# A change to a kernel

A Trainium2 kernel in Tile. Each change is traced through the code before it is run; then its result is given, and at the end why.

## The inputs

From the reference program:

~~~python
kernel_name = 'mk_prb_d4_jaxref_r8_529f4b'
~~~

The reference program's inputs, by name, type and shape:

~~~text
L0_attn_x: float32 [2, 1024, 128]
L0_attn_Wq: float32 [8, 128, 128]
L0_attn_bq: float32 [8, 128]
L0_attn_Wk: float32 [8, 128, 128]
L0_attn_bk: float32 [8, 128]
L0_attn_Wv: float32 [8, 128, 128]
L0_attn_bv: float32 [8, 128]
L0_attn_Wo: float32 [8, 128, 128]
L0_attn_bo: float32 [8, 128]
L0_attn_ln1_s: float32 [8, 128]
L0_attn_ln1_b: float32 [8, 128]
L0_attn_Wf1: float32 [8, 128, 512]
L0_attn_bf1: float32 [8, 512]
L0_attn_Wf2: float32 [8, 512, 128]
L0_attn_bf2: float32 [8, 128]
L0_attn_ln2_s: float32 [8, 128]
L0_attn_ln2_b: float32 [8, 128]
L0_ffn_in_proj_w: float32 [384, 128]
L0_ffn_in_proj_b: float32 [384]
L0_ffn_out_proj_w: float32 [128, 128]
L0_ffn_out_proj_b: float32 [128]
L0_ffn_ln1_g: float32 [128]
L0_ffn_ln1_b: float32 [128]
L0_ffn_ln2_g: float32 [128]
L0_ffn_ln2_b: float32 [128]
L0_ffn_w_group: float32 [128, 4]
L0_ffn_b_group: float32 [4]
L0_ffn_w_expert: float32 [4, 128, 2]
L0_ffn_b_expert: float32 [4, 2]
L0_ffn_w1: float32 [8, 128, 256]
L0_ffn_b1: float32 [8, 256]
L0_ffn_w2: float32 [8, 256, 128]
L0_ffn_b2: float32 [8, 128]
L1_attn_Wq: float32 [128, 128]
L1_attn_Wk: float32 [128, 128]
L1_attn_Wv: float32 [128, 128]
L1_attn_Wf: float32 [128, 256]
L1_attn_g_norm_w: float32 [32]
L1_attn_Wo: float32 [128, 128]
L1_ffn_gate_w: float32 [8, 128]
L1_ffn_W1: float32 [8, 128, 128]
L1_ffn_b1: float32 [8, 128]
L1_ffn_W2: float32 [8, 128, 128]
L1_ffn_b2: float32 [8, 128]
L2_attn_W_in: float32 [128, 512]
L2_attn_conv_w: float32 [256, 1, 4]
L2_attn_conv_b: float32 [256]
L2_attn_W_x: float32 [256, 33]
L2_attn_W_dt: float32 [1, 256]
L2_attn_b_dt: float32 [256]
L2_attn_A_log: float32 [256, 16]
L2_attn_D_param: float32 [256]
L2_attn_W_out: float32 [256, 128]
L2_ffn_gate_w: float32 [14, 128]
L2_ffn_w1: float32 [14, 128, 256]
L2_ffn_b1: float32 [14, 256]
L2_ffn_w2: float32 [14, 256, 128]
L2_ffn_b2: float32 [14, 128]
L3_attn_Wq: float32 [128, 128]
L3_attn_bq: float32 [128]
L3_attn_Wk: float32 [128, 128]
L3_attn_bk: float32 [128]
L3_attn_Wv: float32 [128, 128]
L3_attn_bv: float32 [128]
L3_attn_Wo: float32 [128, 128]
L3_attn_bo: float32 [128]
L3_ffn_w_gate: float32 [352, 128]
L3_ffn_w_up: float32 [352, 128]
L3_ffn_w_down: float32 [128, 352]
~~~

## The kernel

This version passes the check below. Parts that the changes do not touch are left out, as marked.

~~~python
import math
from contextlib import ExitStack
import concourse.bass as bass
import concourse.tile as tile
from concourse import mybir
from concourse._compat import with_exitstack
from concourse.masks import make_identity
F32 = mybir.dt.float32
BF16 = mybir.dt.bfloat16
I32 = mybir.dt.int32
AF = mybir.ActivationFunctionType
ALU = mybir.AluOpType
AX = mybir.AxisListType
PSUM = bass.MemoryType.PSUM
P = 128
B = 2
S = 1024
T = B * S
D = 128
NT = T // P
NTB = S // P
CH = 512
# ... lines 23 to 25 left out
L0_NHEAD = 16
L0_E, L0_EF = 8, 256
L1_H, L1_K, L1_M = 4, 32, 64
# ... lines 29 to 35 left out
def mm(c, out, lhsT, rhs, start=True, stop=True):
    c.nc.tensor.matmul(out, lhsT, rhs, start=start, stop=stop)
def mm_wide(c, out, lhsT, rhs, start=True, stop=True):
    n = rhs.shape[-1]
    for o in range(0, n, CH):
        e = min(n, o + CH)
        mm(c, out[:, o:e], lhsT, rhs[:, o:e], start, stop)
def tt(c, out, a, b, op):
    c.nc.vector.tensor_tensor(out, a, b, op)
def bcast_last(ap, n):
    shape = list(ap.shape)
    return ap.unsqueeze(len(shape)).to_broadcast(shape + [n])
# ... lines 48 to 75 stand in the diff
        ("ln2_s", "L0_attn_ln2_s", 8), ("ln2_b", "L0_attn_ln2_b", 8), ("bf1", "L0_attn_bf1", 32),
        ("m_ln1_g", "L0_ffn_ln1_g", 1), ("m_ln1_b", "L0_ffn_ln1_b", 1), ("m_ln2_g", "L0_ffn_ln2_g", 1),
        ("m_ln2_b", "L0_ffn_ln2_b", 1), ("m_ob", "L0_ffn_out_proj_b", 1),
        ("l3_bq", "L3_attn_bq", 1), ("l3_bk", "L3_attn_bk", 1),
# ... lines 80 to 115 stand in the diff
    mm_wide(c, xc, c.cen_w, r)
    sq = sb.tile([P, n], F32, tag=tags[0], name=f"{tag}_sq")
    nc.scalar.activation(sq, xc, AF.Square)
    var = ps.tile([P, n], F32, tag="mm", name=f"{tag}_var")
    mm_wide(c, var, c.mean_w, sq)
    fac = sb.tile([P, n], F32, tag=tags[1], name=f"{tag}_fac")
    nc.scalar.activation(fac, var, AF.Ln, bias=c.eps[eps])
    nc.scalar.activation(fac, fac, AF.Exp, scale=-0.5)
    if g is None:
        tt(c, out, fac, xc, ALU.mult)
        return
    nc.vector.scalar_tensor_tensor(out, xc, g, fac, ALU.mult, ALU.mult)
    nc.vector.tensor_scalar(out, out, b, None, ALU.add)
def layernorm_all(c, x, out, eps, name):
    tc = c.tc
# ... lines 131 to 150 stand in the diff
        pt = ps.tile([E, CH], F32, tag=tag, name=f"{name}_t{q}")
        for j in range(4):
            c.nc.tensor.transpose(pt[:, j * P : (j + 1) * P], rows[:, 4 * q + j, :], c.ident)
        c.nc.vector.tensor_copy(out[:, q * CH : (q + 1) * CH], pt)
def softmax_last(c, sb, x, name):
    nc = c.nc
    _, A, E = x.shape
    m = sb.tile([P, A], F32, tag=f"{name}_m", name=f"{name}_m")
    nc.vector.tensor_reduce(m, x, AX.X, ALU.max)
    tt(c, x, x, bcast_last(m, E), ALU.subtract)
    nc.scalar.activation(x, x, AF.Exp)
# ... lines 162 to 164 left out
    tt(c, x, x, bcast_last(s, E), ALU.mult)
def first_max(c, sb, x, name):
    nc = c.nc
    _, A, E = x.shape
# ... lines 169 to 171 left out
    tt(c, oh, x, bcast_last(m, E), ALU.is_equal)
# ... lines 173 to 175 left out
    tt(c, oh, oh, bcast_last(first, E), ALU.is_equal)
    return m, oh
def router_logits(c, ps, xT, wr, n, name):
    lg = ps.tile([P, NT, n], F32, tag="lg", name=f"{name}_lg")
    for t in range(NT):
        mm(c, lg[:, t, :], xT[:, t * P : (t + 1) * P], wr)
    return lg
def top_two(c, sb, p, name):
    _, A, E = p.shape
    m1, oh1 = first_max(c, sb, p, f"{name}_1")
    rest = sb.tile([P, A, E], F32, tag=f"{name}_rest", name=f"{name}_rest")
    c.nc.vector.scalar_tensor_tensor(rest, oh1, -4.0, p, ALU.mult, ALU.add)
    m2, oh2 = first_max(c, sb, rest, f"{name}_2")
    return m1, oh1, m2, oh2
def experts(c, sb, ps, acc, xT, w1, w2, b1, combT, F, func, name, after_tiles):
    nc = c.nc
    E, nf = w1.shape[0], F // P
    for e in range(E):
# ... lines 194 to 197 left out
        for ch in range(NCH):
            cs = slice(ch * CH, (ch + 1) * CH)
            wb = ps.tile([P, CH], F32, tag="wb", name=f"{name}_wb_{e}_{ch}")
            mm(c, wb, c.sel[:E, e, :], combT[:, cs])
            for f in range(nf):
                hp = ps.tile([P, CH], F32, tag="hp", name=f"{name}_hp_{e}_{ch}_{f}")
                mm(c, hp, w1t[:, f * P : (f + 1) * P], xT[:, cs])
                h = sb.tile([P, CH], F32, tag="h", name=f"{name}_h_{e}_{ch}_{f}", bufs=3)
                nc.scalar.activation(h, hp, func, bias=b1[:, e * nf + f : e * nf + f + 1])
                tt(c, h, h, wb, ALU.mult)
# ... lines 208 to 218 stand in the diff
def l0_mha(c, w, xT, xnT, r):
    nc, tc = c.nc, c.tc
    HG, HD, NP, NR = 4, 8, 3, 75
    NG = L0_NHEAD // HG
    HT = NTB // 2
    LEAD = 24
    scale = 1.0 / math.sqrt(D // L0_NHEAD)
    with ExitStack() as es:
        wp = es.enter_context(tc.tile_pool(name="mha_w", bufs=1))
        wk = es.enter_context(tc.tile_pool(name="mha_wk", bufs=2))
# ... lines 229 to 240 stand in the diff
            nc.gpsimd.memset(t[:, :, :, HD : HD + 1], 1.0)
            va.append(t)
        qst, kst = [], []
# ... lines 244 to 308 stand in the diff
        def defer(step, fn):
            later.setdefault(step, []).append(fn)
# ... lines 311 to 329 stand in the diff
            mx = maxes[0]
            sc = ps.tile([P, S], F32, tag="mm", name=f"sc{m}")
            mm_wide(c, sc, qst[s % 3][0:72, i, t * P : (t + 1) * P], kst[s % 3][0:72, i, :])
            nc.vector.tensor_reduce(mx[:, t % HT, i : i + 1], sc, AX.X, ALU.max)
            if n % 16 == 15:
                defer(m + 3, lambda: put_max(mx, s, n // 16))
        def put_max(mx, s, h):
            m3 = wk.tile([P, HT, NP, HG], BF16, tag="m3", name=f"m3_{s}_{h}")
            rest = wk.tile([P, HT, HG], F32, tag="mrest", name=f"mrest{s}_{h}")
            nc.vector.tensor_scalar(m3[:, :, 0, :], mx, -1.0, None, ALU.mult)
            nc.vector.scalar_tensor_tensor(rest, mx, -1.0, m3[:, :, 0, :], ALU.mult, ALU.subtract)
            nc.vector.tensor_copy(m3[:, :, 1, :], rest)
            tt(c, m3[:, :, 2, :], rest, m3[:, :, 1, :], ALU.subtract)
            pm = ps.tile([NP * HG, CH], BF16, tag="mm", name=f"pm{s}_{h}")
            for t in range(HT):
                nc.tensor.transpose(pm[:, t * P : (t + 1) * P], m3[:, t].rearrange("p l i -> p (l i)"), ident_b)
            mt = wk.tile([NP * HG, CH], BF16, tag="mt", name=f"mt{s}_{h}")
            nc.scalar.copy(mt, pm)
            for l in range(NP):
# ... lines 349 to 361 stand in the diff
            sums = ps.tile([16, CH], F32, tag="mm", name=f"sums{tag}")
            for g in range(NG):
                mm(c, sums, sums_sel[:, g, :], osb[:, g, cs], g == 0, g == NG - 1)
            rec = wk.tile([16, CH], F32, tag="rec", name=f"rec{tag}")
            nc.scalar.copy(rec, sums)
            flat = wk.tile([P, CH // 8], F32, tag="rflat", name=f"rflat{tag}")
            nc.sync.dma_start(flat, rec.rearrange("h (c x) -> h c x", c=8))
            nc.vector.reciprocal(flat, flat)
            rec2 = wk.tile([16, CH], F32, tag="rec2", name=f"rec2{tag}")
            nc.sync.dma_start(rec2.rearrange("h (c x) -> h c x", c=8), flat)
            def scale_up():
                for g in range(0, NG, 2):
                    rb = ps.tile([P, 2, CH], F32, tag="mm", name=f"rb{tag}_{g}")
                    for k in range(2):
                        mm(c, rb[:, k, :], sums_back[:, g + k].rearrange("p i j -> p (i j)"), rec2)
                    tt(c, osb[:, g : g + 2, cs], osb[:, g : g + 2, cs], rb, ALU.mult)
                defer(step + 10, project)
            def project():
                po = ps.tile([P, CH], F32, tag="mm", name=f"po{tag}")
                for g in range(NG):
                    mm(c, po, woT[:, g, :], osb[:, g, cs], g == 0, g == NG - 1)
# ... lines 383 to 392 stand in the diff
                n = m - LEAD
                if n >= 0:
                    s, k = divmod(n, 32)
                    b, g = divmod(s, NG)
                    h, k = divmod(k, 16)
                    tp, i = divmod(k, HG)
                    cs = slice(h * CH, (h + 1) * CH)
                    if i == 0:
                        exs = []
                        if n % 128 == 0:
                            osb = wk.tile([P, NG, S], F32, tag="osb", name=f"osb{b}", bufs=1)
                    st = ps.tile([P, 2 * CH], F32, tag="mm", name=f"st{n}")
                    for k in range(2):
                        t = 2 * tp + k
                        mm(c, st[:, k * CH : (k + 1) * CH], kst[s % 3][:, i, t * P : (t + 1) * P], qst[s % 3][:, i, cs])
                    ex = wk.tile([P, 2 * CH], F32, tag="ex", name=f"ex{n}", bufs=8)
                    nc.scalar.activation(ex, st, AF.Exp)
                    exs.append(ex)
# ... lines 411 to 423 stand in the diff
def l0_route(c, w, xT, combT):
    nc, tc = c.nc, c.tc
    G, EP = 4, 2
    with tc.tile_pool(name="r0", bufs=1) as sb, tc.tile_pool(name="r0_ps", bufs=1, space=PSUM) as ps:
        wr = sb.tile([P, G + G * EP], F32, tag="wr", name="wr")
        with nc.allow_non_contiguous_dma(reason="a small weight"):
# ... lines 430 to 434 left out
        nc.sync.dma_start(br[:, 0:G], w["L0_ffn_b_group"].partition_broadcast(P))
        nc.sync.dma_start(br[:, G:], w["L0_ffn_b_expert"].rearrange("g e -> (g e)").partition_broadcast(P))
        lg = router_logits(c, ps, xT, wr, G + G * EP, "r0")
        gp = sb.tile([P, NT, G], F32, tag="gp", name="gp")
        tt(c, gp, lg[:, :, 0:G], bcast_mid(br[:, 0:G], NT), ALU.add)
        ep = sb.tile([P, NT, G * EP], F32, tag="ep", name="ep")
        tt(c, ep, lg[:, :, G:], bcast_mid(br[:, G:], NT), ALU.add)
# ... lines 442 to 444 left out
        tmp = sb.tile([P, NT, G * EP], F32, tag="tmp", name="tmp")
        tt(c, tmp.rearrange("p t (g e) -> p (t g) e", e=EP), ep.rearrange("p t (g e) -> p (t g) e", e=EP),
           bcast_last(g_oh.rearrange("p t g -> p (t g)"), EP), ALU.mult)
        esel = sb.tile([P, NT, EP], F32, tag="esel", name="esel")
# ... lines 449 to 451 left out
        tt(c, g_oh, g_oh, bcast_last(g_prob, G), ALU.mult)
        comb = sb.tile([P, NT, G * EP], F32, tag="comb", name="comb")
        cv = comb.rearrange("p t (g e) -> p t g e", e=EP)
        for e in range(EP):
            tt(c, cv[:, :, :, e], g_oh, e_oh[:, :, e : e + 1].to_broadcast([P, NT, G]), ALU.mult)
        transpose_cols(c, ps, combT, comb, "r0")
def l0_moe(c, w, x1, r):
    nc, tc = c.nc, c.tc
    with tc.tile_pool(name="m0", bufs=1) as sb:
# ... lines 461 to 464 left out
        with tc.tile_pool(name="m0_acc", bufs=1, space=PSUM) as pa, tc.tile_pool(name="m0_ps", bufs=2, space=PSUM) as ps:
# ... lines 466 to 468 left out
            def end(ch):
                cs = slice(ch * CH, (ch + 1) * CH)
                mm(c, acc[ch], c.ident, x1[:, cs], False, True)
                nc.vector.tensor_copy(r[:, cs], acc[ch])
            experts(c, sb, ps, acc, x1, w["L0_ffn_w1"], w["L0_ffn_w2"], c.cols["l0_b1"], combT, L0_EF, AF.Relu, "m0", end)
def l0_attn(c, w, xnT, xT):
    nc, tc = c.nc, c.tc
    with tc.tile_pool(name="a0_w", bufs=2) as wp, tc.tile_pool(name="a0", bufs=2) as sb, tc.tile_pool(
        name="a0_y", bufs=2
    ) as yp, tc.tile_pool(name="a0_ps", bufs=4, space=PSUM) as ps:
        y = [xnT[:, b * S : (b + 1) * S] for b in range(B)]
        NF = L0_F // P
        for l in range(L0_LAYERS):
            wqkvo = wp.tile([P, 4, D], F32, tag="wqkvo", name=f"wqkvo{l}")
            for n, key in enumerate(("Wq", "Wk", "Wv", "Wo")):
                nc.sync.dma_start(wqkvo[:, n, :], w[f"L0_attn_{key}"][l])
# ... lines 485 to 488 left out
            def col(key, l=l):
                return c.cols[key][:, l : l + 1]
            def elu1(pq, bias, out, ksum, tag):
                e = sb.tile([P, S], F32, tag="e", name=f"a0_e{tag}")
                nc.scalar.activation(e, pq, AF.Exp, bias=bias)
# ... lines 494 to 498 left out
            for b in range(B):
                tag = f"{l}_{b}"
                pk = ps.tile([P, S], F32, tag="mm", name=f"a0_pk{tag}")
# ... lines 502 to 505 left out
                pv = ps.tile([P, S], F32, tag="mm", name=f"a0_pv{tag}")
                mm_wide(c, pv, wqkvo[:, 2, :], y[b])
                kv = sb.tile([P, 1], F32, tag="kv", name=f"a0_kv{tag}")
                nc.vector.scalar_tensor_tensor(K, pv, col("bv"), K, ALU.add, ALU.mult, accum_out=kv)
                pq = ps.tile([P, S], F32, tag="mm", name=f"a0_pq{tag}")
# ... lines 511 to 521 left out
                pb = ps.tile([P, 1], F32, tag="mm", name=f"a0_pb{tag}")
# ... lines 523 to 530 left out
                pa = ps.tile([P, S], F32, tag="mm", name=f"a0_pa{l}_{b}")
# ... lines 532 to 542 left out
                    ph = ps.tile([P, S], F32, tag="mm", name=f"a0_ph{l}_{b}_{f}")
# ... lines 544 to 547 left out
                pf = ps.tile([P, S], F32, tag="mm", name=f"a0_pf{l}_{b}")
# ... lines 549 to 556 left out
        for b in range(B):
            xb = xT[:, b * S : (b + 1) * S]
            tt(c, xb, xb, y[b], ALU.add)
def layer0(c, w, xT, xnT):
    tc = c.tc
    with tc.tile_pool(name="l0", bufs=1) as sb:
# ... lines 563 to 565 left out
        cols = c.cols
        with tc.tile_pool(name="n0a_sb", bufs=2) as s2, tc.tile_pool(name="n0a_ps", bufs=3, space=PSUM) as ps:
            for b in range(B):
                bs = slice(b * S, (b + 1) * S)
                layernorm(c, s2, ps, r[:, bs], x1[:, bs], S, 1e-5, cols["m_ln1_g"], cols["m_ln1_b"], tag=f"n0a{b}")
        l0_moe(c, w, x1, r)
        with tc.tile_pool(name="n0b_sb", bufs=2) as s2, tc.tile_pool(name="n0b_ps", bufs=3, space=PSUM) as ps:
            for b in range(B):
                bs = slice(b * S, (b + 1) * S)
# ... lines 575 to 577 left out
def l1_gsa_scan(c, w, xnT, oT):
    nc, tc = c.nc, c.tc
    HP = L1_H // 2
    with ExitStack() as es:
        wp = es.enter_context(tc.tile_pool(name="g_w", bufs=1))
        sb = es.enter_context(tc.tile_pool(name="g_sb", bufs=1))
        wk = es.enter_context(tc.tile_pool(name="g_wk", bufs=2))
        ps = es.enter_context(tc.tile_pool(name="g_ps", bufs=2, space=PSUM))
        pa = es.enter_context(tc.tile_pool(name="g_pa", bufs=1, space=PSUM))
        wqkv = wp.tile([P, 3, D], F32, tag="wqkv", name="l1_wqkv")
        for n, key in enumerate(("Wq", "Wk", "Wv")):
# ... lines 589 to 592 left out
        for hp in range(HP):
            rows = slice(64 * hp, 64 * hp + 64)
# ... lines 595 to 606 left out
        for b in range(B):
            xb = xnT[:, b * S : (b + 1) * S]
# ... lines 609 to 611 left out
            for n, dst in enumerate((qT, kT, vT)):
                pq = ps.tile([P, S], F32, tag="bc", name=f"l1_pq{b}_{n}")
# ... lines 614 to 629 left out
            for hp in range(HP):
                rows = slice(64 * hp, 64 * hp + 64)
# ... lines 632 to 659 left out
                for v in range(L1_K):
                    tag = f"{b}_{hp}_{v}"
                    vb = fanned(vT, v, f"l1_vb{tag}")
# ... lines 663 to 671 left out
            sq = sb.tile([P, S], F32, tag="pT", name=f"l1_sq{b}")
# ... lines 673 to 679 left out
            ex = sb.tile([P, NTB, L1_H, L1_K], F32, tag="pr_t", name=f"l1_ex{b}")
# ... lines 681 to 687 left out
def l1_gsa(c, w, xnT, oT):
    nc, tc = c.nc, c.tc
    HM = L1_H * L1_M
    HF = P // 2
    with ExitStack() as es:
        wp = es.enter_context(tc.tile_pool(name="g_w", bufs=1))
        sb = es.enter_context(tc.tile_pool(name="g_sb", bufs=1))
        wk = es.enter_context(tc.tile_pool(name="g_wk", bufs=2))
# ... lines 696 to 729 left out
        with tc.tile_pool(name="g_ps0", bufs=4, space=PSUM) as ps:
# ... lines 731 to 735 left out
                    pq = ps.tile([P, S], F32, tag="mm", name=f"l1_pq{b}_{n}")
# ... lines 737 to 742 left out
                    pk = ps.tile([P, 4, 2, D], F32, tag="mm", name=f"l1_pk{b}_{g}")
# ... lines 744 to 753 left out
                    pz = ps.tile([P, S], F32, tag="mm", name=f"l1_pz{b}_{a}")
# ... lines 755 to 776 left out
            pc = ps.tile([1, 1], F32, tag="mm", name="l1_pc")
# ... lines 778 to 780 left out
        with tc.tile_pool(name="g_ps", bufs=1, space=PSUM) as ps:
# ... lines 782 to 792 left out
                    at = wk.tile([P, L1_H, P], F32, tag="at", name=f"l1_at{tag}")
# ... lines 794 to 819 left out
                    pp = ps.tile([P, 2, P], F32, tag="pp", name=f"l1_pp{tag}")
                    for a in range(2):
                        nc.tensor.transpose(pp[:, a, :], pf[:, a * P : (a + 1) * P], c.ident)
                    pt = wk.tile([P, 2, P], F32, tag="pt", name=f"l1_pt{tag}")
# ... lines 824 to 867 left out
        with tc.tile_pool(name="g_ps1", bufs=2, space=PSUM) as ps:
# ... lines 869 to 872 left out
                ms = ps.tile([P, S], F32, tag="mm", name=f"l1_ms{b}")
# ... lines 874 to 880 left out
def transposed_weight(c, sb, ps, src, name, n=1):
    nc = c.nc
    rows = src.shape[0]
    nat = sb.tile([rows, P], F32, tag=f"{name}_n", name=f"{name}_n")
    nc.sync.dma_start(nat, src)
    pt = ps.tile([P, rows], F32, tag="tw", name=f"{name}_p")
# ... lines 887 to 893 left out
    with tc.tile_pool(name="r1", bufs=1) as sb, tc.tile_pool(name="r1_ps", bufs=1, space=PSUM) as ps:
# ... lines 895 to 913 left out
def layer1(c, w, xT, xnT):
    nc, tc = c.nc, c.tc
    layernorm_all(c, xT, xnT, 1e-5, "n1")
    with tc.tile_pool(name="l1", bufs=1) as sb:
# ... lines 918 to 925 left out
        with tc.tile_pool(name="m1_acc", bufs=1, space=PSUM) as pa, tc.tile_pool(name="m1_ps", bufs=2, space=PSUM) as ps:
# ... lines 927 to 934 left out
def l2_mamba(c, w, xnT, xT):
    nc, tc = c.nc, c.tc
    NH = L2_DI // P
    with ExitStack() as es:
        wp = es.enter_context(tc.tile_pool(name="s_w", bufs=1))
        sb = es.enter_context(tc.tile_pool(name="s_sb", bufs=1))
        wk = es.enter_context(tc.tile_pool(name="s_wk", bufs=2))
        ps = es.enter_context(tc.tile_pool(name="s_ps", bufs=3, space=PSUM))
# ... lines 943 to 960 left out
        for b in range(B):
            xb = xnT[:, b * S : (b + 1) * S]
            xc = sb.tile([P, NH, S], F32, tag="xc", name=f"xc{b}")
            zs = sb.tile([P, NH, S], F32, tag="zs", name=f"zs{b}")
            for a in range(NH):
                px = ps.tile([P, S], F32, tag="mm", name=f"px{b}_{a}")
                mm_wide(c, px, w_in[:, a * P : (a + 1) * P], xb)
                nc.scalar.copy(pre[:, a, PAD:], px)
                pz = ps.tile([P, S], F32, tag="mm", name=f"pz{b}_{a}")
# ... lines 970 to 979 left out
                pr = ps.tile([n, S], F32, tag="mm", name=f"p{key}{b}")
# ... lines 981 to 991 left out
                pd = ps.tile([P, S], F32, tag="mm", name=f"pd{b}_{a}")
# ... lines 993 to 1005 left out
                py = pa.tile([P, S], F32, tag="py", name=f"py{b}_{a}")
# ... lines 1007 to 1010 left out
                    pb = ps.tile([P, S], F32, tag="mm", name=f"pb{tag}")
# ... lines 1012 to 1016 left out
                    pc = ps.tile([P, S], F32, tag="mm", name=f"pc{tag}")
# ... lines 1018 to 1025 left out
            po = ps.tile([P, S], F32, tag="mm", name=f"s_po{b}")
            for k in range(2):
                cs = slice(k * CH, (k + 1) * CH)
# ... lines 1029 to 1032 left out
def l2_route(c, w, xT, combT):
    nc, tc = c.nc, c.tc
    E = L2_E
    with tc.tile_pool(name="r2", bufs=1) as sb, tc.tile_pool(name="r2_ps", bufs=1, space=PSUM) as ps:
# ... lines 1037 to 1052 left out
def layer2(c, w, xT, xnT):
# ... lines 1054 to 1056 left out
    with tc.tile_pool(name="l2", bufs=1) as sb:
# ... lines 1058 to 1061 left out
        with tc.tile_pool(name="m2_acc", bufs=1, space=PSUM) as pa, tc.tile_pool(name="m2_ps", bufs=2, space=PSUM) as ps:
# ... lines 1063 to 1065 left out
            def end(ch):
                cs = slice(ch * CH, (ch + 1) * CH)
# ... lines 1068 to 1072 left out
def l3_attn(c, w, xnT, oT):
    nc, tc = c.nc, c.tc
    scale = D ** -0.5
    with ExitStack() as es:
        wp = es.enter_context(tc.tile_pool(name="t_w", bufs=1))
        sb = es.enter_context(tc.tile_pool(name="t_sb", bufs=1))
        wk = es.enter_context(tc.tile_pool(name="t_wk", bufs=2))
        wT = {}
        with tc.tile_pool(name="t_ps0", bufs=2, space=PSUM) as ps0:
# ... lines 1082 to 1090 left out
        ps = es.enter_context(tc.tile_pool(name="t_ps", bufs=2, space=PSUM))
        pt = es.enter_context(tc.tile_pool(name="t_pt", bufs=1, space=PSUM))
        po = es.enter_context(tc.tile_pool(name="t_po", bufs=2, space=PSUM))
        for b in range(B):
            xb = xnT[:, b * S : (b + 1) * S]
            qT = sb.tile([P, S], F32, tag="qT", name=f"t_q{b}")
            kT = sb.tile([P, S], F32, tag="kT", name=f"t_k{b}")
            for key, dst, bias in (("Wq", qT, "l3_bq"), ("Wk", kT, "l3_bk")):
                pq = ps.tile([P, S], F32, tag="mm", name=f"t_p{key}{b}")
# ... lines 1100 to 1102 left out
            pv = ps.tile([P, NTB, D], F32, tag="mm", name=f"t_pv{b}")
# ... lines 1104 to 1107 left out
            for t in range(NTB):
                n = (t + 1) * P
                sc = ps.tile([P, S], F32, tag="mm", name=f"t_sc{b}_{t}")
# ... lines 1111 to 1124 left out
                tp = pt.tile([P, NTB, P], F32, tag="tp", name=f"t_tp{b}_{t}")
# ... lines 1126 to 1159 left out
def layer3(c, w, xT, xnT, out):
    nc, tc = c.nc, c.tc
    layernorm_all(c, xT, xnT, 1e-5, "n3")
    I = L3_I
    NI = (I + P - 1) // P
    TG = 4
    with tc.tile_pool(name="l3", bufs=1) as sb:
# ... lines 1167 to 1173 left out
        with tc.tile_pool(name="f_ps0", bufs=2, space=PSUM) as ps:
            woT = transposed_weight(c, sb, ps, w["L3_attn_Wo"], "l3_wo")
            with tc.tile_pool(name="f_q0", bufs=1) as qp:
                wn = qp.tile([P, 2 * NI * D + I], F32, tag="wn", name="f_wn")
# ... lines 1178 to 1183 left out
                nc.sync.dma_start(wn[:, 2 * NI * D :], w["L3_ffn_w_down"])
                wq = qp.tile([P, 2 * NI * D + I], F32, tag="wq", name="f_wq")
                fp4(c, qp, wn.rearrange("p (n k) -> p n k", k=16), wq.rearrange("p (n k) -> p n k", k=16), "f_w")
                for n in range(2):
                    tp = ps.tile([P, NI * D], F32, tag="tp", name=f"f_tp{n}")
                    for i in range(NI):
                        o = (n * NI + i) * D
                        nc.tensor.transpose(tp[:, i * D : (i + 1) * D], wq[:, o : o + D], c.ident)
                    nc.vector.tensor_copy(guT[:, n, :], tp[:, :I])
                tp = ps.tile([P, NI * D], F32, tag="tp", name="f_tpd")
                for i in range(NI):
                    k = min(P, I - i * P)
                    o = 2 * NI * D + i * P
                    nc.tensor.transpose(tp[:k, i * D : (i + 1) * D], wq[:, o : o + k], c.ident)
                    nc.vector.tensor_copy(dnT[:k, i, :], tp[:k, i * D : (i + 1) * D])
            with tc.tile_pool(name="f_q1", bufs=1) as qp:
                xt = qp.tile([P, NT, D], F32, tag="xt", name="f_xt")
                for q in range(NT // 4):
                    tp = ps.tile([P, CH], F32, tag="tp", name=f"f_tx{q}")
                    for j in range(4):
                        t = 4 * q + j
                        nc.tensor.transpose(tp[:, j * P : (j + 1) * P], xnT[:, t * P : (t + 1) * P], c.ident)
                    nc.scalar.copy(xt[:, 4 * q : 4 * q + 4, :].rearrange("p t d -> p (t d)"), tp)
                xv = xt.rearrange("p t (n k) -> p (t n) k", k=16)
                fp4(c, qp, xv, xv, "f_x")
                for q in range(NT // 4):
                    tp = ps.tile([P, CH], F32, tag="tp", name=f"f_tq{q}")
                    for j in range(4):
                        nc.tensor.transpose(tp[:, j * P : (j + 1) * P], xt[:, 4 * q + j, :], c.ident)
                    nc.scalar.copy(xqT[:, q * CH : (q + 1) * CH], tp)
        ov = out.rearrange("b (t p) d -> p (b t) d", p=P)
        with tc.tile_pool(name="f", bufs=2) as fp, tc.tile_pool(name="f_ps", bufs=2, space=PSUM) as ps:
            for q in range(NT // TG):
# ... lines 1217 to 1228 left out
                for j in range(TG):
                    t = q * TG + j
                    ts = slice(t * P, (t + 1) * P)
                    tp = ps.tile([P, NI * P], F32, tag="th", name=f"f_th{t}")
                    hT = fp.tile([P, NI, P], F32, tag="hT", name=f"f_hT{t}")
                    for i in range(NI):
                        k = min(P, I - i * P)
                        nc.tensor.transpose(tp[:k, i * P : (i + 1) * P], h[:, j, i * P : i * P + k], c.ident)
                    nc.scalar.copy(hT[:, : NI - 1, :].rearrange("p i t -> p (i t)"), tp[:, : (NI - 1) * P])
                    k = I - (NI - 1) * P
                    nc.scalar.copy(hT[:k, NI - 1, :], tp[:k, (NI - 1) * P :])
                    pf = ps.tile([P, D], F32, tag="pf", name=f"f_pf{t}")
                    mm(c, pf, xT[:, ts], c.ident, True, False)
                    mm(c, pf, oT[:, ts], woT, False, False)
                    mm(c, pf, c.ones[0:1, :], bo, False, False)
# ... lines 1244 to 1246 left out
                    nc.vector.tensor_copy(ot[:, j, :], pf)
                nc.sync.dma_start(ov[:, q * TG : (q + 1) * TG, :], ot)
@with_exitstack
def four_layers(ctx: ExitStack, tc: tile.TileContext, w: dict, out: bass.AP):
    c = Ctx()
    c.nc, c.tc = tc.nc, tc
    xp = ctx.enter_context(tc.tile_pool(name="x", bufs=1))
# ... lines 1254 to 1261 stand in the diff
    layer3(c, w, xT, xnT, out)
_OUTS = [((2, 1024, 128), "float32")]
def kernel(**inputs):
    import numpy as _np
    import concourse.bacc as _bacc
    import concourse.tile as _tile
    from concourse import mybir as _mybir
# ... lines 1269 to 1271 left out
    for name, value in inputs.items():
        a = _np.ascontiguousarray(value)
        arrays[f"in_{name}_dram"] = a
        args[name] = nc.dram_tensor(f"in_{name}_dram", a.shape, _mybir.dt.from_np(a.dtype), kind="ExternalInput").ap()
    outs = []
    for i, (shape, dtype) in enumerate(_OUTS):
        dt = _mybir.dt.from_np(_np.dtype(dtype))
        outs.append(nc.dram_tensor(f"out_{i}_dram", shape, dt, kind="ExternalOutput").ap())
# ... lines 1280 to 1283 left out
~~~

## The check

Each version is built for the chip and then run in the instruction-level simulator with its race detector on. The run must end, and the outputs must be finite and agree with the reference within bounds. A version can fail by a data race, a semaphore race, a deadlock, NaN or inf, wrong values, a read of memory that it has not written, or a refusal by the build. The simulator fills memory that was never written with NaN and refuses most reads of bytes that still belong to an earlier tile. Tile gives a tile its slot at its first write; tiles of one tag take their slots in the order in which the code first writes them, while other ready work may be reordered; a deadlock over slots is found when the kernel is built.

## Change 1, to the kernel above

~~~diff
--- before.py
+++ after.py
@@ -48,28 +48,32 @@
 def bcast_mid(ap, n):
     p, k = ap.shape
     return ap.unsqueeze(1).to_broadcast([p, n, k])
-def setup(c, w):
-    nc, tc, cp, ident = c.nc, c.tc, c.const, c.ident
+def setup(c):
+    nc, cp = c.nc, c.const
+    c.ident = cp.tile([P, P], F32, tag="ident", name="ident")
+    make_identity(nc, c.ident)
+    c.cen_w = cp.tile([P, P], F32, tag="cen_w", name="cen_w")
+    nc.vector.tensor_scalar(c.cen_w, c.ident, -1.0 / D, None, ALU.add)
     c.mean_w = cp.tile([P, P], F32, tag="mean_w", name="mean_w")
     nc.vector.memset(c.mean_w, 1.0 / D)
-    c.cen_w = cp.tile([P, P], F32, tag="cen_w", name="cen_w")
-    nc.vector.tensor_scalar(c.cen_w, ident, -1.0 / D, None, ALU.add)
-    c.tiny = cp.tile([P, 1], F32, tag="tiny", name="tiny")
-    nc.vector.memset(c.tiny, 1e-30)
-    c.ones = cp.tile([P, P], F32, tag="ones", name="ones")
-    nc.vector.memset(c.ones, 1.0)
-    c.ones_row = cp.tile([1, CH], F32, tag="ones_row", name="ones_row")
-    nc.vector.memset(c.ones_row, 1.0)
     c.eps = {}
     for n, v in enumerate((1e-5, 1e-6)):
         t = cp.tile([P, 1], F32, tag=f"eps{n}", name=f"eps{n}")
         nc.vector.memset(t, v)
         c.eps[v] = t
+def setup_rest(c):
+    nc, cp = c.nc, c.const
+    c.tiny = cp.tile([P, 1], F32, tag="tiny", name="tiny")
+    nc.gpsimd.memset(c.tiny, 1e-30)
+    c.ones = cp.tile([P, P], F32, tag="ones", name="ones")
+    nc.gpsimd.memset(c.ones, 1.0)
     c.sel = cp.tile([16, 16, P], F32, tag="sel", name="sel")
-    nc.vector.tensor_copy(c.sel, bcast_last(ident[0:16, 0:16], P))
+    nc.gpsimd.tensor_copy(c.sel, bcast_last(c.ident[0:16, 0:16], P))
     c.iota = cp.tile([P, 16], F32, tag="iota", name="iota")
     for e in range(16):
         nc.gpsimd.memset(c.iota[:, e : e + 1], float(e))
+def load_rows(c, w, sb):
+    nc, cp = c.nc, c.const
     rows1 = [
         ("bq", "L0_attn_bq", 8), ("bk", "L0_attn_bk", 8), ("bv", "L0_attn_bv", 8), ("bo", "L0_attn_bo", 8),
         ("ln1_s", "L0_attn_ln1_s", 8), ("ln1_b", "L0_attn_ln1_b", 8), ("bf2", "L0_attn_bf2", 8),
@@ -80,36 +84,36 @@
         ("conv_b", "L2_attn_conv_b", 2), ("b_dt", "L2_attn_b_dt", 2), ("D", "L2_attn_D_param", 2),
         ("l1_b1", "L1_ffn_b1", 8), ("gnorm", None, 1),
     ]
-    rows2 = [("l0_b1", "L0_ffn_b1", 16), ("l2_b1", "L2_ffn_b1", 28), ("m_ib", "L0_ffn_in_proj_b", 3)]
+    rows2 = [("l0_b1", "L0_ffn_b1", 16), ("l2_b1", "L2_ffn_b1", 28)]
     c.cols = {}
-    with tc.tile_pool(name="rows", bufs=1) as rp, tc.tile_pool(name="rows_ps", bufs=1, space=PSUM) as pp:
-        for n, rows in enumerate((rows1, rows2)):
-            total = sum(r[2] for r in rows)
-            rt = rp.tile([total, P], F32, tag=f"rows{n}", name=f"rows{n}")
-            at = 0
-            for i, (key, src, k) in enumerate(rows):
-                eng = nc.sync if i % 2 else nc.scalar
-                if src is None:
-                    for h in range(L1_H):
-                        eng.dma_start(rt[at : at + 1, h * 32 : (h + 1) * 32], w["L1_attn_g_norm_w"].unsqueeze(0))
-                elif len(w[src].shape) == 1:
-                    eng.dma_start(rt[at : at + k, :], w[src].rearrange("(a p) -> a p", p=P))
-                elif w[src].shape[1] == P:
-                    eng.dma_start(rt[at : at + k, :], w[src])
-                else:
-                    m = w[src].shape[1] // P
-                    v = w[src].rearrange("l (a p) -> l a p", p=P)
-                    for l in range(w[src].shape[0]):
-                        eng.dma_start(rt[at + l * m : at + (l + 1) * m, :], v[l])
-                at += k
-            ps = pp.tile([P, total], F32, tag=f"rows_ps{n}", name=f"rows_ps{n}")
-            nc.tensor.transpose(ps, rt, ident[:total, :total])
+    loaded = []
+    for n, rows in enumerate((rows1, rows2)):
+        total = sum(r[2] for r in rows)
+        rt = sb.tile([total, P], F32, tag=f"rows{n}", name=f"rows{n}")
+        loaded.append((rt, rows, total))
+        at = 0
+        for key, src, k in rows:
+            if src is None:
+                for h in range(L1_H):
+                    nc.sync.dma_start(rt[at : at + 1, h * 32 : (h + 1) * 32], w["L1_attn_g_norm_w"].unsqueeze(0))
+            elif len(w[src].shape) == 1:
+                nc.sync.dma_start(rt[at : at + k, :], w[src].rearrange("(a p) -> a p", p=P))
+            elif w[src].shape[1] == P:
+                nc.sync.dma_start(rt[at : at + k, :], w[src])
+            else:
+                nc.sync.dma_start(rt[at : at + k, :], w[src].rearrange("l (a p) -> (l a) p", p=P))
+            at += k
+    def turn(ps):
+        for n, (rt, rows, total) in enumerate(loaded):
+            pt = ps.tile([P, total], F32, tag="mm", name=f"rows_ps{n}")
+            nc.tensor.transpose(pt, rt, c.ident[:total, :total])
             ct = cp.tile([P, total], F32, tag=f"cols{n}", name=f"cols{n}")
-            nc.vector.tensor_copy(ct, ps)
+            nc.vector.tensor_copy(ct, pt)
             at = 0
             for key, _, k in rows:
                 c.cols[key] = ct[:, at : at + k]
                 at += k
+    return turn
 def layernorm(c, sb, ps, r, out, n, eps, g=None, b=None, tag="ln", tags=("ln_sq", "ln_fac")):
     nc = c.nc
     xc = ps.tile([P, n], F32, tag="mm", name=f"{tag}_xc")
@@ -131,20 +135,6 @@
     with tc.tile_pool(name=f"{name}_sb", bufs=2) as sb, tc.tile_pool(name=f"{name}_ps", bufs=3, space=PSUM) as ps:
         for b in range(B):
             layernorm(c, sb, ps, x[:, b * S : (b + 1) * S], out[:, b * S : (b + 1) * S], S, eps, tag=f"{name}{b}")
-def load_x(c, x_dram, xT):
-    nc, tc = c.nc, c.tc
-    with tc.tile_pool(name="ld", bufs=1) as sb, tc.tile_pool(name="ld_ps", bufs=2, space=PSUM) as ps:
-        xt = sb.tile([P, NT, D], F32, tag="xt", name="xt")
-        src = x_dram.rearrange("b (t p) d -> p (b t) d", p=P)
-        for q in range(4):
-            (nc.scalar if q % 2 else nc.sync).dma_start(xt[:, 4 * q : 4 * q + 4, :], src[:, 4 * q : 4 * q + 4, :])
-        ident = c.ident = c.const.tile([P, P], F32, tag="ident", name="ident")
-        make_identity(nc, ident)
-        for q in range(4):
-            pt = ps.tile([P, CH], F32, tag="pt", name=f"pt{q}")
-            for j in range(4):
-                nc.tensor.transpose(pt[:, j * P : (j + 1) * P], xt[:, 4 * q + j, :], c.ident)
-            nc.vector.tensor_copy(xT[:, q * CH : (q + 1) * CH], pt)
 def transpose_cols(c, ps, out, rows, name, tag="tr"):
     E = rows.shape[2]
     for q in range(NT // 4):
@@ -208,11 +198,11 @@
                 mm(c, acc[ch], w2t[:, f, :], h, start=False, stop=False)
     for ch in range(NCH):
         after_tiles(ch)
-def split3(c, wk, x, out, name, bufs=2):
+def split3(c, wk, x, out, name, bufs=2, rtag="split_r", p=P):
     nc = c.nc
     n = x.shape[-1]
     nc.scalar.copy(out[:, 0, :], x)
-    rest = wk.tile([P, n], F32, tag="split_r", name=f"{name}_r", bufs=bufs)
+    rest = wk.tile([p, n], F32, tag=rtag, name=f"{name}_r", bufs=bufs)
     tt(c, rest, x, out[:, 0, :], ALU.subtract)
     nc.scalar.copy(out[:, 1, :], rest)
     tt(c, out[:, 2, :], rest, out[:, 1, :], ALU.subtract)
@@ -229,12 +219,16 @@
         dp = es.enter_context(tc.tile_pool(name="mha_d", bufs=1, space=bass.MemoryType.DRAM))
         ps = es.enter_context(tc.tile_pool(name="mha_ps", bufs=3, space=PSUM))
         pav = es.enter_context(tc.tile_pool(name="mha_av", bufs=1, space=PSUM))
-        wn = wk.tile([P, 3, D], F32, tag="ex", name="wn", bufs=8)
-        nc.sync.dma_start(wn, w["L0_ffn_in_proj_w"].rearrange("(a p) d -> p a d", p=P))
-        won = wk.tile([P, D], F32, tag="ex", name="won", bufs=8)
-        nc.sync.dma_start(won, w["L0_ffn_out_proj_w"])
-        vb = wp.tile([P, D], F32, tag="vb", name="vb")
-        nc.sync.dma_start(vb, w["L0_ffn_in_proj_b"][2 * D : 3 * D].partition_broadcast(P))
+        xt = wp.tile([P, NT, D], F32, tag="xt", name="xt")
+        src = w["L0_attn_x"].rearrange("b (t p) d -> p (b t) d", p=P)
+        for q in range(4):
+            (nc.scalar if q % 2 else nc.sync).dma_start(xt[:, 4 * q : 4 * q + 4, :], src[:, 4 * q : 4 * q + 4, :])
+        setup(c)
+        def turn_x(q):
+            pt = ps.tile([P, CH], F32, tag="mm", name=f"pt{q}")
+            for j in range(4):
+                nc.tensor.transpose(pt[:, j * P : (j + 1) * P], xt[:, 4 * q + j, :], c.ident)
+            nc.vector.tensor_copy(xT[:, q * CH : (q + 1) * CH], pt)
         va = []
         for b in range(B):
             t = wp.tile([P, NTB, L0_NHEAD, HD + 1], F32, tag=f"va{b}", name=f"va{b}")
@@ -244,65 +238,91 @@
         for n in range(3):
             qst.append(wp.tile([NR, HG, S], BF16, tag=f"qst{n}", name=f"qst{n}"))
             kst.append(wp.tile([NR, HG, S], BF16, tag=f"kst{n}", name=f"kst{n}"))
-            nc.gpsimd.memset(kst[n], 1.0)
+        one = wp.tile([NR - 72, S], BF16, tag="one", name="one")
+        nc.vector.memset(one, 1.0)
+        for n in range(3):
+            nc.gpsimd.dma_start(kst[n][72:NR], one.unsqueeze(1).to_broadcast([NR - 72, HG, S]))
+        wn = wk.tile([P, 3, D], F32, tag="ex", name="wn", bufs=8)
+        nc.scalar.dma_start(wn, w["L0_ffn_in_proj_w"].rearrange("(a p) d -> p a d", p=P))
+        bqk = wp.tile([P, 2], F32, tag="bqk", name="bqk")
+        with nc.allow_non_contiguous_dma(reason="a small vector"):
+            nc.sync.dma_start(bqk, w["L0_ffn_in_proj_b"][0 : 2 * D].rearrange("(a p) -> p a", p=P))
+        won = wp.tile([P, D], F32, tag="won", name="won")
+        nc.scalar.dma_start(won, w["L0_ffn_out_proj_w"])
+        vb = wp.tile([P, D], F32, tag="vb", name="vb")
+        nc.sync.dma_start(vb, w["L0_ffn_in_proj_b"][2 * D : 3 * D].partition_broadcast(P))
+        wT = wp.tile([P, 3, D], F32, tag="wT", name="wT")
+        qbias = wp.tile([P, 1], F32, tag="qbias", name="qbias")
+        ident_b = wp.tile([P, P], BF16, tag="ident_b", name="ident_b")
+        nc.vector.tensor_copy(ident_b, c.ident)
         avs = []
         for h in range(2):
             t = pav.tile([P, CH], F32, tag=f"av{h}", name=f"av{h}")
             nc.vector.memset(t, 0.0)
             avs.append(t)
-        wT = wp.tile([P, 3, D], F32, tag="wT", name="wT")
-        pt = ps.tile([P, 3, D], F32, tag="mm", name="pt_w")
-        for a in range(3):
-            nc.tensor.transpose(pt[:, a, :], wn[:, a, :], c.ident)
-        nc.scalar.copy(wT, pt)
-        qbias = wp.tile([P, 1], F32, tag="qbias", name="qbias")
-        nc.vector.tensor_scalar(qbias, c.cols["m_ib"][:, 0:1], scale, None, ALU.mult)
-        ident_b = wp.tile([P, P], BF16, tag="ident_b", name="ident_b")
-        nc.vector.tensor_copy(ident_b, c.ident)
+        def turn_weights():
+            pt = ps.tile([P, 3, D], F32, tag="mm", name="pt_w")
+            for a in range(3):
+                nc.tensor.transpose(pt[:, a, :], wn[:, a, :], c.ident)
+            nc.scalar.copy(wT, pt)
+            nc.vector.tensor_scalar(qbias, bqk[:, 0:1], scale, None, ALU.mult)
         scr = []
         for b in range(B):
-            bs = slice(b * S, (b + 1) * S)
-            xb = xnT[:, bs]
-            layernorm(c, wk, ps, xT[:, bs], xb, S, 1e-5, tag=f"n0{b}", tags=("x32", "split_r"))
-            parts = []
-            for a, bias, f in ((1, c.cols["m_ib"][:, 1:2], 1.0), (0, qbias, scale)):
-                pq = ps.tile([P, S], F32, tag="mm", name=f"pq{b}_{a}")
-                mm_wide(c, pq, wT[:, a, :], xb)
-                x32 = wk.tile([P, S], F32, tag="x32", name=f"x32{b}_{a}")
-                nc.scalar.activation(x32, pq, AF.Identity, bias=bias, scale=f)
-                x3 = wk.tile([P, NP, S], BF16, tag="x3", name=f"x3{b}_{a}")
-                split3(c, wk, x32, x3, f"sp{b}_{a}")
-                d = dp.tile([NP, P, S], BF16, tag=f"scr{b}_{a}", name=f"scr{b}_{a}")
-                for e in range(NP):
-                    (nc.sync if a else nc.gpsimd).dma_start(d[e], x3[:, e, :])
-                parts.append(d)
-            scr.append((parts[1], parts[0]))
-            pv = ps.tile([P, NTB, D], F32, tag="mm", name=f"pv{b}")
-            for t in range(NTB):
-                mm(c, pv[:, t, :], xb[:, t * P : (t + 1) * P], wT[:, 2, :])
-            for t in range(NTB):
-                tt(c, va[b][:, t, :, 0:HD], pv[:, t, :].rearrange("p (h j) -> p h j", j=HD),
+            scr.append([dp.tile([NP, HD, L0_NHEAD, S], BF16, tag=f"scr{b}_{a}", name=f"scr{b}_{a}") for a in range(2)])
+        def norm(b, o):
+            cs = slice(b * S + o, b * S + o + CH)
+            xc = ps.tile([P, CH], F32, tag="mm", name=f"n0_xc{b}_{o}")
+            mm(c, xc, c.cen_w, xT[:, cs])
+            sq = wk.tile([P, CH], F32, tag="x32", name=f"n0_sq{b}_{o}")
+            nc.scalar.activation(sq, xc, AF.Square)
+            var = ps.tile([P, CH], F32, tag="mm", name=f"n0_var{b}_{o}")
+            mm(c, var, c.mean_w, sq)
+            fac = wk.tile([P, CH], F32, tag="fac", name=f"n0_fac{b}_{o}")
+            nc.scalar.activation(fac, var, AF.Ln, bias=c.eps[1e-5])
+            nc.scalar.activation(fac, fac, AF.Exp, scale=-0.5)
+            tt(c, xnT[:, cs], fac, xc, ALU.mult)
+        def split(b, o, a):
+            cs = slice(b * S + o, b * S + o + CH)
+            bias, f = ((qbias, scale), (bqk[:, 1:2], 1.0))[a]
+            pq = ps.tile([P, CH], F32, tag="mm", name=f"pq{b}_{o}_{a}")
+            mm(c, pq, wT[:, a, :], xnT[:, cs])
+            x32 = wk.tile([P, CH], F32, tag="x32", name=f"x32{b}_{o}_{a}")
+            nc.scalar.activation(x32, pq, AF.Identity, bias=bias, scale=f)
+            x3 = wk.tile([P, NP, CH], BF16, tag="x3", name=f"x3{b}_{o}_{a}", bufs=4)
+            split3(c, wk, x32, x3, f"sp{b}_{o}_{a}")
+            for e in range(NP):
+                (nc.gpsimd, nc.sync)[a].dma_start(
+                    scr[b][a][e, :, :, o : o + CH].rearrange("j h s -> h j s"), x3[:, e, :]
+                )
+        def values(b, g):
+            pv = ps.tile([P, 4, D], F32, tag="mm", name=f"pv{b}_{g}")
+            for n in range(4):
+                t = 4 * g + n
+                mm(c, pv[:, n, :], xnT[:, b * S + t * P : b * S + (t + 1) * P], wT[:, 2, :])
+            for n in range(4):
+                tt(c, va[b][:, 4 * g + n, :, 0:HD], pv[:, n, :].rearrange("p (h j) -> p h j", j=HD),
                    vb.rearrange("p (h j) -> p h j", j=HD), ALU.add)
         woT = wp.tile([P, NG, D], F32, tag="woT", name="woT")
-        wop = wk.tile([P, NG, HG, 32], F32, tag="ex", name="wop", bufs=8)
-        nc.vector.memset(wop, 0.0)
-        for g in range(NG):
-            nc.vector.tensor_copy(
-                wop[:, g, :, 0:HD], won[:, g * 32 : (g + 1) * 32].rearrange("p (i j) -> p i j", j=HD)
-            )
-        pt2 = ps.tile([P, NG, D], F32, tag="mm", name="pt_wo")
-        for g in range(NG):
-            nc.tensor.transpose(pt2[:, g, :], wop[:, g].rearrange("p i j -> p (i j)"), c.ident)
-        nc.scalar.copy(woT, pt2)
         sums_sel = wp.tile([P, NG, 16], F32, tag="sums_sel", name="sums_sel")
-        nc.vector.memset(sums_sel, 0.0)
         sums_back = wp.tile([16, NG, HG, 32], F32, tag="sums_back", name="sums_back")
-        for g in range(NG):
-            nc.vector.tensor_copy(
-                sums_sel[:, g, g * HG : (g + 1) * HG],
-                c.ident.rearrange("p (i j) -> p i j", j=32)[:, :, HD],
-            )
-            nc.vector.tensor_copy(sums_back[:, g], bcast_last(c.ident[0:16, g * HG : (g + 1) * HG], 32))
+        def ends():
+            wop = wp.tile([P, NG, HG, 32], F32, tag="wop", name="wop")
+            nc.vector.memset(wop, 0.0)
+            for g in range(NG):
+                nc.vector.tensor_copy(
+                    wop[:, g, :, 0:HD], won[:, g * 32 : (g + 1) * 32].rearrange("p (i j) -> p i j", j=HD)
+                )
+            pt2 = ps.tile([P, NG, D], F32, tag="mm", name="pt_wo")
+            for g in range(NG):
+                nc.tensor.transpose(pt2[:, g, :], wop[:, g].rearrange("p i j -> p (i j)"), c.ident)
+            nc.scalar.copy(woT, pt2)
+            nc.vector.memset(sums_sel, 0.0)
+            for g in range(NG):
+                nc.vector.tensor_copy(
+                    sums_sel[:, g, g * HG : (g + 1) * HG],
+                    c.ident.rearrange("p (i j) -> p i j", j=32)[:, :, HD],
+                )
+                nc.vector.tensor_copy(sums_back[:, g], bcast_last(c.ident[0:16, g * HG : (g + 1) * HG], 32))
         NS = B * NG
         maxes = [None]
         later = {}
@@ -311,19 +331,19 @@
         def load_stacks(s):
             b, g = divmod(s, NG)
             q, k = qst[s % 3], kst[s % 3]
-            qd, kd = scr[b]
-            rows = slice(32 * g, 32 * g + 32)
-            kv = kd[:, rows, :].rearrange("l (i j) s -> l j i s", j=HD)
-            qv = qd[:, rows, :].rearrange("l (i j) s -> l j i s", j=HD)
+            hs = slice(HG * g, HG * g + HG)
             for a in range(NP):
-                for e in range(NP):
-                    at = 24 * a + HD * e
-                    nc.sync.dma_start(k[at : at + HD], kv[e])
-                    nc.gpsimd.dma_start(q[at : at + HD], qv[a])
+                at = slice(NP * HD * a, NP * HD * (a + 1))
+                nc.sync.dma_start(k[at].rearrange("p i s -> p (i s)"),
+                                  scr[b][1][:, :, hs, :].rearrange("e j i s -> (e j) (i s)"))
+                nc.gpsimd.dma_start(
+                    q[at].rearrange("p i s -> p (i s)"),
+                    scr[b][0][a, :, hs, :].rearrange("j i s -> j (i s)").unsqueeze(0).to_broadcast([NP, HD, HG * S]),
+                )
         def find_max(m):
             s, n = divmod(m, 32)
             t, i = divmod(n, HG)
-            if n == 0:
+            if n == 0 and s:
                 load_stacks(s)
             if n % 16 == 0:
                 maxes[0] = wk.tile([P, HT, HG], F32, tag="maxes", name=f"maxes{s}_{n}", bufs=3)
@@ -349,13 +369,12 @@
                 (nc.sync, nc.gpsimd, nc.sync)[l].dma_start(
                     qst[s % 3][72 + l : 73 + l, :, h * CH : (h + 1) * CH], mt[l * HG : (l + 1) * HG, :]
                 )
-        def weigh(s, h, tp, exs):
+        def weigh(s, h, t, exs):
             b, g = divmod(s, NG)
-            for k in range(2):
-                t = 2 * tp + k
-                for i in range(HG):
-                    mm(c, avs[h][32 * i : 32 * i + HD + 1, :], va[b][:, t, g * HG + i, :],
-                       exs[i][:, k * CH : (k + 1) * CH], t == 0, t == NTB - 1)
+            o = t % 2 * CH
+            for i in range(HG):
+                mm(c, avs[h][32 * i : 32 * i + HD + 1, :], va[b][:, t, g * HG + i, :],
+                   exs[i][:, o : o + CH], t == 0, t == NTB - 1)
         def finish(b, h, osb, step):
             tag = f"{b}_{h}"
             cs = slice(h * CH, (h + 1) * CH)
@@ -383,10 +402,31 @@
                 at = slice(b * S + h * CH, b * S + (h + 1) * CH)
                 nc.vector.scalar_tensor_tensor(r[:, at], po, c.cols["m_ob"], xnT[:, at], ALU.add, ALU.add)
             defer(step + 6, scale_up)
-        late = None
         osb = None
         n_max = 32 * NS
         with tc.manual_schedule(engines={mybir.EngineType.PE}):
+            turn_x(0)
+            turn_x(1)
+            turn_weights()
+            norm(0, 0)
+            norm(0, CH)
+            for o in (0, CH):
+                for a in (1, 0):
+                    split(0, o, a)
+            load_stacks(0)
+            values(0, 0)
+            values(0, 1)
+            turn_x(2)
+            turn_x(3)
+            for n, o in enumerate((0, CH)):
+                defer(4 + 4 * n, lambda o=o: norm(1, o))
+                defer(12 + 4 * n, lambda o=o: split(1, o, 1))
+                defer(20 + 4 * n, lambda o=o: split(1, o, 0))
+                defer(28 + 4 * n, lambda n=n: values(1, n))
+            defer(40, ends)
+            turn_rows = load_rows(c, w, wp)
+            defer(44, lambda: turn_rows(ps))
+            setup_rest(c)
             for m in range(LEAD + n_max):
                 for fn in later.pop(m, ()):
                     fn()
@@ -411,13 +451,14 @@
                 if m < n_max:
                     find_max(m)
                 if n >= 0 and i == HG - 1:
-                    def weighed(s=s, h=h, tp=tp, exs=exs, osb=osb, b=b, g=g, cs=cs, m=m):
-                        weigh(s, h, tp, exs)
-                        if tp == HT - 1:
+                    def weighed(t, s=s, h=h, exs=exs, osb=osb, b=b, g=g, cs=cs, m=m):
+                        weigh(s, h, t, exs)
+                        if t == NTB - 1:
                             nc.scalar.copy(osb[:, g, cs], avs[h])
                             if g == NG - 1:
-                                defer(m + 8, lambda: finish(b, h, osb, m + 8))
-                    defer(m + 3, weighed)
+                                defer(m + 10, lambda: finish(b, h, osb, m + 10))
+                    for k in range(2):
+                        defer(m + 3 + 2 * k, lambda t=2 * tp + k, f=weighed: f(t))
             while later:
                 for fn in later.pop(min(later)):
                     fn()
@@ -1254,8 +1295,6 @@
     c.const = ctx.enter_context(tc.tile_pool(name="const", bufs=1))
     xT = xp.tile([P, T], F32, tag="xT", name="xT")
     xnT = xp.tile([P, T], F32, tag="xnT", name="xnT")
-    load_x(c, w["L0_attn_x"], xT)
-    setup(c, w)
     layer0(c, w, xT, xnT)
     layer1(c, w, xT, xnT)
     layer2(c, w, xT, xnT)
~~~

### Trace

**1. The diff, hunk by hunk.**
- `setup` splits into `setup(c)` (ident, cen_w, mean_w, eps), `setup_rest(c)` (tiny, ones, sel, iota on gpsimd) and `load_rows`; `ones_row` and column `m_ib` go.
- `load_rows` DMAs into `wp` tiles `rows0`/`rows1`; its returned `turn(ps)` transposes through tag "mm" into `cols0`/`cols1`.
- `load_x` goes; `turn_x(q)` replaces it.
- `split3` gains defaulted `rtag` and `p`.
- `l0_mha`: `xt`, `one`, `bqk`, `won`, `wop` sit in `wp`; the kst memset becomes a DMA of ones into rows 72:75; DRAM `scr` becomes `[NP, HD, 16, S]`; norm, split and values run in 512-column chunks, batch 1 deferred.
- `load_stacks` uses 24-row DMAs; stack 0 loads explicitly.
- `weigh` takes one t, deferred m+3 and m+5; `finish` goes to m+10.
- `four_layers` drops `load_x` and `setup`.

**2. Names before first use.** `setup(c)` runs inside `l0_mha` before `turn_x`, so `c.ident`, `c.cen_w`, `c.mean_w` and `c.eps[1e-5]` exist. `c.cols = {}` is set in `load_rows` and filled at step 44. Its first printed reader is `c.cols["m_ob"]` in `project`, step 155 at the earliest (step 4). `bqk` replaces `m_ib`: column 0 is q bias, column 1 is k bias, from "(a p) -> p a". No printed line reads `c.ones_row`; layer3 uses `c.ones[0:1, :]`. Lines 563 to 565 (presumably r, x1 and the mha call) are left out.

**3. Does scr keep the old layout?** In x3, partition p = 8h + j. The destination `"j h s -> h j s"` is [16, 8, 512] against a [128, 512] source, so row p lands at head h, lane j. Differing ranks of equal count already appear in `dma_start(flat, rec.rearrange(...))`. On reading, "(e j)" merges because the e step, 8·16·S, is eight j steps of 16·S; "(i s)" merges because i steps by S. k row 24a+8e+j receives part e. The q source `[a, :, hs, :]` broadcast over 3 gives row 24a+8e+j part a. Old code: `k[at] <- kv[e]`, `q[at] <- qv[a]`. Same pairing. `scr[b][0]` is q and `[1]` is k, agreeing with `((qbias, scale), (bqk[:, 1:2], 1.0))[a]` and `wT[:, a, :]`.

Is each part written before its read? `load_stacks(0)` is traced after all four `split(0, ...)`. s = 4, the first of b = 1, loads at m = 128; the splits of batch 1 are traced at steps 12, 16, 20 and 24. These are pool tiles, so Tile supplies the waits.

**4. The deferred schedule by hand.** A group's i = 3 step m puts t = 2tp at m+3 and t = 2tp+1 at m+5; the next group gives m+7 and m+9, so t runs 0 to 7 in order and the start/stop flags fit. End of b = 0: n = 111 is m = 135; t = 7 at 140, finish 145, scale_up 151, project 155. For h = 1: m = 151, t = 7 at 156, finish 161, scale_up 167, project 171.

Can osb (one slot) block? Batch 1's osb is first written after n = 143, m = 167, t = 7 at step 172. Project at 171 is the last reader of the old one. One step of room, in the right order.

Can ex (8 slots) block? Group tiles come at steps m-3..m, the next group at m+1..m+4, and the ninth tile at m+5. At m+5 `later.pop(m, ())` runs before `st`, so the odd weigh precedes the new ex on PE. The release comes first. `wn` occupies one ex slot, but its last reader is `turn_weights`.

The last trip, m = 279, defers to 282 and 284; `while later` pops the smallest key and drains the rest.

**5. Are rows 72:75 of kst covered?** Formerly the whole tile was memset to 1.0. `st` reads all 75 rows. Rows 0 to 71 come from the three k DMAs, rows 72 to 74 from `one.unsqueeze(1).to_broadcast([3, HG, S])`, whose source was memset by vector. qst rows 72 to 74 come from `put_max`: at step 18 for h = 0 (st from 24) and 34 for h = 1 (st from 40). All bytes read have a writer.

**6. xT, xnT and va.** `turn_x(0)` and `turn_x(1)` write columns 0..1023 before `norm(0, ...)`; `turn_x(2)` and `turn_x(3)` precede the loop and so `norm(1, ...)` at steps 4 and 8. `values(1, n)` at 28 and 32 reads tokens normalised at 4 and 8. va's ninth column still has its gpsimd memset. va[1] is first read for n ≥ 128. `ends` at 40 fills woT, sums_sel and sums_back long before 145.

**7. PSUM.** Tag "mm" is at most 4 KiB, two banks, times 3 = 6 banks; av0 and av1 take 2, making 8. `norm` holds xc and var together, two of three slots. Every closure's mm tiles are consumed by instructions traced with it, so in-order PE finds each slot's earlier readers already traced. The av outputs start at partitions 32i, as before; avs[h] is copied at t = 7 and next written 16 steps on.

**8. SBUF in bytes per partition.** Outside: x 16384, const 11104 (sel 8192, cols0 504 padded to 512), r and x1 taken as 16384: 43872. wp: xt 8192, va 9216, stacks 49152, one 2048, woT/sums_sel/sums_back/wop 6400, rows 1024, small ones 2880: 78912. wk: ex 32768, osb 16384, x3 12288, x32 4096, fac 4096, split_r 4096, rest 11264: 84992. The sum is 207776. The Trainium skill puts usable SBUF at about 208 KiB (212992), leaving about 5.2 KB; it fits unless the unseen lines of `layer0` hold more than r and x1.

**9. rows.** Totals: rows1 sums to 126, rows2 to 44, both within 128 partitions. "l (a p) -> (l a) p" on a contiguous source writes the rows that the former loop over l wrote. Transposes use `c.ident[:total, :total]`.

**10. Engine legality.** The gpsimd ops in `setup_rest` touch SBUF only. The Trainium skill says GpSimd cannot reach PSUM; sel copies from ident in SBUF. No gpsimd or sync DMA casts: x3, scr, qst, kst and one are all BF16.

**11. Weighing.** No read without a writer, no slot cycle and no wrong pairing appears. The riskiest new access is the ninth ex tile against the odd weigh at m+5, closed by the pop at the top of the loop; next come osb at 172 after 171 and the SBUF total. The unseen lines (ones_row, layer0 tiles) leave some doubt. The forecast is a pass.

Verdict before the run: it passes the check (chance of passing: 82 in 100).

### Result

The version passed the check. It also gave the right result on a Trainium2 chip.

## Why change 1 passed

A near version deadlocked:

~~~text
DeadlockException: Deadlock detected!
Tile ex15_704 (needed by I-705, InstActivation from kernel.py::449) is waiting for a slot of tag 'ex' of pool 'mha_wk' (bufs=8); all of that tag's slots are held by ex10_651, ex11_660, ex12_673, ex13_682, ex14_695, ex8_606, ex9_622, won_119.
If the tiles on a line above must be live at the same time, raise bufs= for their tag or give some of them another tag.
  line 1319, in kernel: with _tile.TileContext(nc) as tc:
~~~

From that version to this one:

~~~diff
--- before.py
+++ after.py
@@ -248,5 +248,5 @@
         with nc.allow_non_contiguous_dma(reason="a small vector"):
             nc.sync.dma_start(bqk, w["L0_ffn_in_proj_b"][0 : 2 * D].rearrange("(a p) -> p a", p=P))
-        won = wk.tile([P, D], F32, tag="ex", name="won", bufs=8)
+        won = wp.tile([P, D], F32, tag="won", name="won")
         nc.scalar.dma_start(won, w["L0_ffn_out_proj_w"])
         vb = wp.tile([P, D], F32, tag="vb", name="vb")
@@ -307,5 +307,5 @@
         sums_back = wp.tile([16, NG, HG, 32], F32, tag="sums_back", name="sums_back")
         def ends():
-            wop = wk.tile([P, NG, HG, 32], F32, tag="ex", name="wop", bufs=8)
+            wop = wp.tile([P, NG, HG, 32], F32, tag="wop", name="wop")
             nc.vector.memset(wop, 0.0)
             for g in range(NG):
~~~

Change 1 moves the `wop` work from before the loop into `ends`, run by `defer(40, ends)`, while tag `ex` has eight slots. That is where it could most easily have broken. `ex8` to `ex11` are still owed the odd weigh of step 40 when `ex12` to `ex15` are written at steps 36 to 39, so eight `ex` tiles are live at once and fill the tag exactly.

In the near version `won` also sat in `ex` and is read only in `ends`. The message names exactly that: at `ex15` the slots hold `ex8` to `ex14` and `won`. The cycle, likely: `ends` was registered before the step-40 weigh, so on PE, under `tc.manual_schedule`, its transposes of `wop` come first. `wop`, also in `ex`, is first written after `ex15`. `ex15` needs `won` or `ex8` to `ex11` freed, and those wait for `ends` or for the weigh behind it.

`won = wp.tile(...)` and `wop = wp.tile(...)` remove both tiles from the tag. Moving `won` alone would leave `wop` as a ninth tile at step 40 (not run). In the kernel before change 1 both were used before the loop, so neither met a full tag. That tiles of one tag are first written in code order is given by the check's text; that they share the tag's `bufs` slots is shown by the message.

The trace in hindsight. Step 4 decided it: eight live `ex` tiles, the ninth at m+5 after the pop. It treats `wn` as the only guest of the tag, which is true here, but does not ask what `won` or `wop` would do there.

Step 7 is false: "next written 16 steps on". For h = 0 the copy is at step 44 (n = 15, m = 39, plus 5) and the next weigh at step 62 (n = 35, m = 59, plus 3), 18 steps on.

The other numbers recount correctly, the 207776 bytes included. Step 8 assumed r and x1, which stand on left-out lines; the result settles that the total fits. Steps 2 and 11 left `ones_row` and the tiles of `layer0` open; the pass settles those too.

To carry over. When work is moved into a later step of a software-pipelined loop, count the loop's live tiles at that step against `bufs`, and add every tile the moved work reads or writes under the same tag.
